# A change to a kernel

A Trainium2 kernel in raw Bass. Each change is traced through the code before it is run; then its result is given, and at the end why.

## The inputs

From the reference program:

~~~python
kernel_name = 'mk_recurrent_d1_jaxref_r4_5720d6'
~~~

The reference program's inputs, by name, type and shape:

~~~text
L0_attn_x: float32 [2, 2048, 256]
L0_attn_Ws: float32 [16, 256]
L0_attn_bs: float32 [16]
L0_attn_Wi: float32 [16, 256]
L0_attn_bi: float32 [16]
L0_attn_Wo: float32 [256, 16]
L0_attn_bo: float32 [256]
L0_attn_Wg: float32 [256, 256]
L0_attn_bg: float32 [256]
L0_attn_ln_w: float32 [256]
L0_attn_ln_b: float32 [256]
L0_attn_A: float32 [16, 16]
L0_ffn_input_ids: int32 [2, 128]
L0_ffn_gate_w: float32 [16, 256]
L0_ffn_gate_b: float32 [16]
L0_ffn_w13: float32 [16, 256, 256]
L0_ffn_w2: float32 [16, 256, 128]
L0_ffn_w13_s: float32 [256, 256]
L0_ffn_w2_s: float32 [256, 128]
~~~

## The kernel

This version passes the check below. Parts that the changes do not touch are left out, as marked.

~~~python
import concourse.bass as bass
from concourse import mybir
from contextlib import ExitStack
import numpy as np
PHASE_TILES = (12, 8, 12)
GROUP_TILES = (4, 4, 4, 8, 4, 4, 4)
EXPERTS, CHOICES, TILES = 16, 4, 32
FULL_FIRST = PHASE_TILES[0] * CHOICES - EXPERTS + 1
FULL_SECOND = (PHASE_TILES[0] + PHASE_TILES[1]) * CHOICES - 2 * EXPERTS + 1
MAIN_PAGES = TILES * CHOICES
PAGES = MAIN_PAGES + EXPERTS
def recurrent_gated_moe(nc: bass.Bass, x, w13t, w2t, router_wt, router_b, gate_wt, gate_b_row, state_wt, input_wt,
                        state_b, input_b, rec_at, out_wt, out_b_row, ln_w, ln_b, out, x_slots, y_slots,
                        h_states):
    f32, f16, bf16, i32, u32 = (mybir.dt.float32, mybir.dt.float16, mybir.dt.bfloat16, mybir.dt.int32,
                                mybir.dt.uint32)
    ALU, ACT, AX = mybir.AluOpType, mybir.ActivationFunctionType, mybir.AxisListType
    P = 128
    T, D = x.shape
    KD = D // P
    NT = T // P
    E = router_wt.shape[2]
    N = rec_at.shape[0]
    F = w2t.shape[0]
# ... lines 25 to 27 left out
    BT = 4
    NB = NT // BT
# ... lines 30 to 43 left out
    PAIRS = [*range(E, E + OPEN_AT, 2), *range(0, E, 2), *range(E + OPEN_AT, PAGES, 2)]
    NPAIR = len(PAIRS)
# ... lines 46 to 60 left out
    WG, W2 = KD * 2 * F, D
# ... lines 62 to 65 left out
    SLOTS = 3
# ... lines 67 to 72 left out
    STEPS = (WARM, L)
    VL = 8
    ROOT_GUESS, ROOT_STEPS = float(0x5F3759DF), 3
# ... lines 76 to 81 stand in the diff
    FIN_RING = 3
    XF_RING = 2
    XM_RING = 2
# ... lines 85 to 88 left out
    HEAD_FIRST = [sum(6 if a in TURN_AT else 4 for a in range(b)) for b in range(NB + 1)]
    PER_HEAD_STEP, PER_HALF_SCATTER, PER_HALF_GATHER = 1.4, 1.65, 1.3
    HEAD_FREE = 3
    HEAD_SCATTERS = HEAD_FREE + int(HEAD_FIRST[NB] * PER_HEAD_STEP)
    SCATTER_HALF, GATHER_HALF = 5, 74
    ctx = ExitStack()
    with ctx:
        def sb(name, shape, dt=f32):
            return ctx.enter_context(nc.sbuf_tensor(name, shape, dt))
        def sem(name):
            return ctx.enter_context(nc.semaphore(name))
        w_all = sb("w_all", [P, E, WE], f16)
        w_shared = sb("w_shared", [P, WE], f16)
        mix_sb = sb("mix_sb", [P, NT, D])
        sh_hT = sb("sh_hT", [P, 2, T], f16)
        xn_parts = sb("xn_parts", [P, XN_RING, BT, 2, D], f16)
# ... lines 105 to 109 left out
        H_rows = x_flat[:, 0:T // 2].bitcast(f16)
# ... lines 111 to 113 left out
        H_p = x_flat[:, r_at + 3 * BW:r_at + 4 * BW].bitcast(f16).rearrange("p (i c j) -> p i c j", i=2, j=L)
        u_tok = x_flat[:, r_at + BW:r_at + 2 * BW].rearrange("p (i g n) -> p i g n", i=BT, g=G)
        x_m = x_flat[:, r_at:r_at + XM_RING * FT * D].rearrange("p (r n d) -> p r n d", r=XM_RING, n=FT)
        f_at = r_at + XM_RING * FT * D
        x_fin = x_flat[:, f_at:f_at + XF_RING * FT * D].rearrange("p (r n d) -> p r n d", r=XF_RING, n=FT)
# ... lines 119 to 125 stand in the diff
        xT_at = [mix_sb[:, (b + 1) * BT:(b + 2) * BT, :].rearrange("p n d -> p (n d)") for b in range(NB - 1)]
        xT_at.append(y_ring[:, :, :, :].rearrange("p r b d -> p (r b d)")[:, 0:BT * D])
# ... lines 128 to 138 stand in the diff
            at[0] += width
            assert at[0] <= 6 * D
            v = v if dt is f32 else v.bitcast(dt)
            return v.rearrange(pattern, **dims) if pattern else v
        gate_f = scratch_of(KD * D, "p (k d) -> p k d", k=KD)
        state_f = scratch_of(2 * KD * N, "p (i k n) -> p i k n", i=2, k=KD)
        state_rep = scratch_of(KD * G * N, "p (k g n) -> p k g n", k=KD, g=G)
        state_sum = scratch_of(KD * N, "p (k n) -> p k n", k=KD)
        state_w = scratch_of(KD * N, "p (k n) -> p k n", k=KD)
        lnb_rep = scratch_of(KD * P, "p (k m) -> p k m", k=KD)
# ... lines 149 to 156 left out
        ident_f, ident_h = sb("ident_f", [P, P]), sb("ident_h", [P, P], f16)
        shift_f = sb("shift_f", [P, P])
        before_h, ones_h = sb("before_h", [P, P], f16), sb("ones_h", [P, P], f16)
        ones_col = sb("ones_col", [P, 1])
        zero_h = sb("zero_h", [P, 2 * D], f16)
        zero_e = sb("zero_e", [P, E])
        lnw_sb, lnb_sb = sb("lnw_sb", [P, KD]), sb("lnb_sb", [P, KD])
        router_f, rs_p = sb("router_f", [P, KD, E]), sb("rs_p", [P, 2, KD, RS], f16)
        router_bias = sb("router_bias", [P, E])
        gate_p = sb("gate_p", [P, 2, KD, D], f16)
# ... lines 167 to 170 left out
        bias_part = sb("bias_part", [1, 3, D], f16)
        outw_f, outw_c, outw_rows = sb("outw_f", [P, D]), sb("outw_c", [P, D], f16), sb("outw_rows", [P, D], f16)
# ... lines 173 to 179 left out
        idx_h = sb("idx_h", [P, GT, TOPK], f16)
        iota_e, open_row = sb("iota_e", [P, E], f16), sb("open_row", [P, E])
        place = sb("place", [P, 2])
        chosen = sb("chosen", [P, NT, TOPK, E], f16)
        chosen_2 = sb("chosen_2", [P, GT, 2, E], f16)
        chosen_any = sb("chosen_any", [P, NT, E], f16)
# ... lines 186 to 197 left out
        passed_h = sb("passed_h", [P, 1], f16)
# ... lines 199 to 205 left out
        bank = [ctx.enter_context(nc.psum_tensor(f"bank{i}", [P, 512], f32)) for i in range(8)]
        TP, ROUTE, SG, SU, GATE = [bank[0], bank[1]], [bank[2], bank[6]], bank[4], bank[5], bank[7]
        GATES = [GATE, bank[3]]
        RANK_BANK = [bank[3], bank[1], bank[7]]
# ... lines 210 to 216 stand in the diff
        ys_view = y_slots.rearrange("(b p) d -> p b d", p=P)
        def routed(n, part, tiles=1):
# ... lines 219 to 221 left out
        SCAN = bank[6]
# ... lines 223 to 245 left out
        x_slotted = [sem(f"x_slotted{b}") for b in range(NB)]
        xb_in = [sem(f"x_block_in{i}") for i in range(XB_RING)]
        y_out = [sem(f"y_out{i}") for i in range(YS_RING)]
# ... lines 249 to 258 left out
        x_lo, xT_lo, choose_step, any_done, page_step, slot_step = (
            sem("x_lo"), sem("xT_lo"), sem("choose_step"), sem("any_done"), sem("page_step"), sem("slot_step"))
        slots_made, passed_step, passed_int, experts_step = (sem("slots_made"), sem("passed_step"), sem("passed_int"),
                                                             sem("experts_step"))
        w_lo, sh_hidden, sh_lo, gate_pre = sem("w_lo"), sem("sh_hidden"), sem("sh_lo"), sem("gate_pre")
# ... lines 264 to 267 left out
        u_scaled, scan_carry, flag_step, h_lo_state = (sem("u_scaled"), sem("scan_carry"), sem("flag_step"),
                                                       sem("h_lo_state"))
        q_low_done = sem("q_low_done")
        pair_hidden, pair_lo, pair_hT = sem("pair_hidden"), sem("pair_lo"), sem("pair_hT")
        mix_gated, mix_done, combined, product, summed = (sem("mix_gated"), sem("mix_done"), sem("combined"),
                                                          sem("product"), sem("summed"))
# ... lines 274 to 287 stand in the diff
            eng.wait_ge(s, 1)
            eng.sem_inc(s, -1)
# ... lines 290 to 298 left out
        UNIT_PAIR = tuple(40 + 10 * c // 3 for c in range(10))
# ... lines 300 to 305 left out
        UNIT_SLOT = {SLOTS * p: c for c, p in enumerate(UNIT_PAIR)}
        MIX_SLOT = {93 + 6 * c: c for c in range(NU)}
        def mix_place(slot, offset):
            return MIX_SLOT.get(slot - offset)
# ... lines 310 to 313 left out
                    return p, at_ // 3 * 2 + at_ % 3
            return None
# ... lines 316 to 322 stand in the diff
            return [(k, j) for j in range(FT) for k in range(TOPK)]
        def xb_at(n):
            return (n + XB_SHIFT) % XB_RING
        def under(n):
            first, width = xb_at(n) * PW // 2, PW // 2
            stages = range(first // WH, (first + width - 1) // WH + 1)
            return [max(w for w in range(E + 1) if w % STAGES == i) for i in stages]
        def y_landed(n):
            return 16 * (n // YS_RING + 1)
        block = ctx.enter_context(nc.Block())
        @block.sync
        def _(eng):
# ... lines 335 to 344 left out
            def fill(s, first, end):
                rows = x_slots[first * P:end * P, :].rearrange("(p b) w -> p b w", p=P)
# ... lines 347 to 360 left out
            for b in range(X_RING, NB):
# ... lines 362 to 371 left out
            def load_blocks(n):
                b = PAIRS[n]
# ... lines 374 to 380 stand in the diff
                if n == PHASE_PAIR[2]:
# ... lines 382 to 388 stand in the diff
                eng.dma_start(ys_view[:, b:b + 2, :], y_ring[:, n % YS_RING, :, :]).then_inc(y_out[n % YS_RING], 16)
            def load_x_again(c):
# ... lines 391 to 414 left out
            def beside(slot):
# ... lines 416 to 422 left out
                    load_x_again(c)
                if (c := unit_place(slot, STORE)) is not None:
# ... lines 425 to 433 stand in the diff
                beside(SLOTS * n + 1)
                beside(SLOTS * n + 2)
            store_y(NPAIR - 1)
            for c in range(len(UNIT_PAIR), NU):
# ... lines 438 to 446 left out
        def _(eng):
            for t in (zero_h[:, :], ident_h[:, :], ident_f[:, :], shift_f[:, :], rec_bd[:, :], zero_e[:, :]):
# ... lines 449 to 457 left out
            for j, (t, base) in enumerate(((ident_h, 0), (ident_f, 0), (shift_f, N))):
# ... lines 459 to 466 left out
            def head_step(i):
                b = max(b for b in range(NB) if HEAD_FIRST[b] <= i)
# ... lines 469 to 475 left out
                elif at_ == 1:
                    eng.wait_ge(sh_up_u, b + 1)
                elif at_ == 2:
                    eng.wait_ge(gate_mm, 2 * b + 1)
                elif at_ == 3 and b in TURN_AT:
                    eng.wait_ge(logits, TURN_AT[b] + 1)
# ... lines 482 to 491 stand in the diff
                elif i >= HEAD_SCATTERS:
                    half_pair(SCATTER_HALF + int((i - HEAD_SCATTERS) / PER_HALF_SCATTER))
            def beside_gather(i):
                h = GATHER_HALF + int(i / PER_HALF_GATHER)
                if h <= 2 * NPAIR:
                    half_pair(h)
            def slot_x(s):
                for n in range(TILE0[s], TILE0[s] + PHASE_TILES[s]):
# ... lines 500 to 504 left out
                    for k in range(TOPK):
                        beside_scatter(n * TOPK + k)
                        eng.indirect_dma_start(
                            out=x_slots,
# ... lines 509 to 511 left out
            def gather_y(c):
                r = c % FIN_RING
                if c == 0 or READY_PAIR[c] > READY_PAIR[c - 1]:
                    for n in range(READY_PAIR[c] - YS_RING, READY_PAIR[c]):
                        eng.wait_ge(y_out[n % YS_RING], y_landed(n))
                if c == 0:
                    for b in range(NB):
# ... lines 519 to 531 left out
            eng.wait_ge(x_normed, NB)
# ... lines 533 to 536 left out
        def _(eng):
            def transposed(s, src_of, n, signal):
                tb = TP[s][:, :].bitcast(f16)
                for j in range(n):
                    t = eng.transpose(tb[:, j * P:(j + 1) * P], src_of(j), ident_h[:, :])
                t.then_inc(signal, 1)
            def x_transpose_part(b, part):
                s, made, taken = b % XN_RING, (x_hi, x_lo)[part], (xT_hi, xT_lo)[part]
                eng.wait_ge(made, b + 1)
                if b == NB - 1 and part == 1:
# ... lines 547 to 554 left out
            def route_batch(b):
                order = [(pa, pw, k) for k in range(KD) for pa in range(2) for pw in range(2)]
                eng.wait_ge(xT_hi, b + 1)
                eng.wait_ge(xT_lo, b + 1)
                if b:
                    eng.wait_ge(scored, b)
# ... lines 561 to 567 left out
            def rank(g):
# ... lines 569 to 571 left out
                if g == SECOND_GROUP:
                    eng.wait_ge(xT_lo, NB - 1)
# ... lines 574 to 606 left out
            def bias_products():
# ... lines 608 to 615 left out
                for k in range(KD):
                    mm = eng.matmul(GATE[:, 0:D], lnb_rep[:, k, :], gate_f[:, k, :], start=k == 0, stop=k == KD - 1)
                mm.then_inc(gate_b_mm, 1)
            def gates(b, half):
                if b == 0 and half == 0:
                    eng.wait_ge(gate_w_step, KD + 2)
                    eng.wait_ge(gate_b_step, 2)
                    eng.wait_ge(state_b_step, 2)
                elif b == 0:
# ... lines 625 to 627 left out
                else:
                    eng.wait_ge(gate_pre, 2 * b - 1 + half)
                for i2 in range(2):
                    i = half * 2 + i2
                    steps = [(k, pz, pw) for k in range(KD) for pz, pw in SPLIT3]
# ... lines 633 to 636 left out
            def shared_up(b):
# ... lines 638 to 642 left out
                for half, bk, signal in ((0, SG, sh_up_g), (1, SU, sh_up_u)):
                    steps = [(k, px, pw) for k in range(KD) for px, pw in SPLIT3]
                    for j, (k, px, pw) in enumerate(steps):
                        at_w = pw * WH + (2 * k + half) * F
                        mm = eng.matmul(bk[:, :], w_shared[:, at_w:at_w + F], xT[b][:, px, k, :], start=j == 0,
# ... lines 648 to 653 left out
            eng.wait_ge(state_step, KD + 4)
# ... lines 655 to 664 left out
            for b in range(NB):
# ... lines 666 to 676 left out
                if b < NB - 1:
# ... lines 678 to 687 left out
                    expert_value[b0 + i] = v
            def weights_of(b, first, end):
# ... lines 690 to 711 stand in the diff
                        load_experts(b)
# ... lines 713 to 739 stand in the diff
            def u_transpose():
                eng.wait_ge(u_scaled, 2)
                eng.wait_ge(diagonal, 2)
                eng.wait_ge(gate_pre, 2 * NB)
# ... lines 744 to 780 left out
            def out_mix(c):
# ... lines 782 to 786 left out
                for j in range(FT):
                    n = c * FT + j
                    mm = eng.matmul(SP[0][:, j * D:(j + 1) * D], H_rows[0:HK, n * P:(n + 1) * P], outw_rows[0:HK, :],
                                    start=True, stop=True)
                mm.then_inc(mix_mm, 1)
            def shared_down(c):
                if c == 0:
# ... lines 794 to 796 left out
                    eng.wait_ge(sh_hi, NB)
                    eng.wait_ge(sh_lo, NB)
                else:
                    eng.wait_ge(combined, FT * (TOPK * (c - 1) + 1))
                for j in range(FT):
                    n = c * FT + j
                    for i, (ph, pw) in enumerate(SPLIT3):
                        mm = eng.matmul(SP[1][:, j * D:(j + 1) * D], sh_hT[:, ph, n * P:(n + 1) * P],
                                        w_shared[:, pw * WH + WG:pw * WH + WG + W2], start=i == 0, stop=i == 2)
                mm.then_inc(sh_down, 1)
            def beside(slot):
# ... lines 808 to 822 left out
                if (c := mix_place(slot, 0)) is not None:
                    out_mix(c)
# ... lines 825 to 847 stand in the diff
        def _(eng):
            def norm_stats(b):
# ... lines 850 to 886 left out
            def x_low(b):
                s = b % XN_RING
                eng.wait_ge(x_hi, b + 1)
                eng.tensor_tensor(xn_parts[:, s, :, 1, :], xn_f[:, b % 2, :, :], xn_parts[:, s, :, 0, :],
                                  ALU.subtract).then_inc(x_lo, 1)
            def x_transposed(b):
                eng.wait_ge(x_t, 2 * b + 2)
                eng.tensor_copy(xT[b][:, 1, :, :], TP[1][:, :].bitcast(f16).rearrange("p (k t) -> p k t", k=KD))\
                    .then_inc(xT_lo, 1)
            def choose_scores(g):
                nt, at_ = GROUP_TILES[g], GRP_STEPS[g]
                r = slice(GRP0[g], GRP0[g] + nt)
                eng.wait_ge(scored, (GRP0[g] + nt - 1) // BT + 1)
# ... lines 900 to 937 left out
            def pages_first():
# ... lines 939 to 952 left out
                eng.scalar_tensor_tensor(out=first_row[:, :], in0=end, scalar=float(P), in1=full_rows[:, :], op0=ALU.mult,
                                         op1=ALU.subtract).then_inc(page_step, 1)
            def room_first():
                eng.wait_ge(page_step, 7)
                eng.scalar_tensor_tensor(out=room[0][:, :], in0=full_rows[:, :], scalar=float(P), in1=count_cols(0),
                                         op0=ALU.add, op1=ALU.subtract).then_inc(page_step, 1)
                eng.wait_ge(page_step, 8)
                eng.scalar_tensor_tensor(out=row_at[0][:, :], in0=open_row[:, :], scalar=float(P), in1=room[0][:, :],
                                         op0=ALU.add, op1=ALU.subtract).then_inc(page_step, 1)
            def pages_second():
# ... lines 963 to 967 left out
                eng.tensor_tensor(over[:, :], count_cols(1), room[0][:, :], ALU.subtract).then_inc(page_step, 1)
# ... lines 969 to 976 left out
                eng.tensor_tensor(part[:, :], touched, full, ALU.subtract).then_inc(page_step, 1)
# ... lines 978 to 984 left out
                eng.tensor_tensor(start_1[:, :], end_full, full, ALU.subtract).then_inc(page_step, 1)
                eng.wait_ge(page_step, base + 10)
                eng.scalar_tensor_tensor(out=jump_1[:, :], in0=start_1[:, :], scalar=float(P), in1=room[0][:, :],
                                         op0=ALU.mult, op1=ALU.subtract).then_inc(page_step, 1)
                eng.tensor_tensor(jump_2[:, :], end_part, part[:, :], ALU.subtract).then_inc(page_step, 1)
                eng.wait_ge(page_step, base + 12)
                eng.tensor_tensor(jump_1[:, :], jump_1[:, :], row_at[0][:, :], ALU.subtract).then_inc(page_step, 1)
                eng.tensor_tensor(jump_2[:, :], jump_2[:, :], end_full, ALU.subtract).then_inc(page_step, 1)
                eng.wait_ge(page_step, base + 14)
                eng.tensor_scalar(jump_2[:, :], jump_2[:, :], float(P), None, ALU.mult).then_inc(page_step, 1)
            def room_second():
# ... lines 996 to 998 left out
                eng.scalar_tensor_tensor(out=room[1][:, :], in0=touched, scalar=float(P), in1=over[:, :], op0=ALU.mult,
                                         op1=ALU.subtract).then_inc(page_step, 1)
# ... lines 1001 to 1007 left out
            def pages_over(g):
# ... lines 1009 to 1011 left out
                eng.tensor_tensor(over[:, :], count_cols(i + 1), room[i][:, :], ALU.subtract).then_inc(page_step, 1)
# ... lines 1013 to 1018 left out
            def pages_placed(g):
# ... lines 1020 to 1025 left out
                eng.tensor_tensor(start_1[:, :], end, new, ALU.subtract).then_inc(page_step, 1)
                eng.wait_ge(page_step, base + 6)
                eng.scalar_tensor_tensor(out=jump_1[:, :], in0=start_1[:, :], scalar=float(P), in1=room[i][:, :],
                                         op0=ALU.mult, op1=ALU.subtract).then_inc(page_step, 1)
                eng.wait_ge(page_step, base + 7)
                eng.tensor_tensor(jump_1[:, :], jump_1[:, :], row_at[i][:, :], ALU.subtract).then_inc(page_step, 1)
            def room_left(g):
# ... lines 1033 to 1036 left out
                eng.scalar_tensor_tensor(out=room[i + 1][:, :], in0=new, scalar=float(P), in1=over[:, :], op0=ALU.mult,
                                         op1=ALU.subtract).then_inc(page_step, 1)
# ... lines 1039 to 1097 left out
            def weights_low(n):
# ... lines 1099 to 1101 left out
                eng.scalar_tensor_tensor(out=dst[:, WH:WE], in0=st, scalar=WS, in1=dst[:, 0:WH], op0=ALU.mult,
                                         op1=ALU.subtract).then_inc(w_lo, 1)
            def state_weights():
# ... lines 1105 to 1109 left out
                eng.tensor_copy(state_rep[:, :, :, :],
                                state_sum[:, :, None, :].to_broadcast([P, KD, G, N])).then_inc(state_step, 1)
# ... lines 1112 to 1114 left out
                eng.wait_ge(state_step, 2 + KD)
                eng.tensor_copy(rs_p[:, 0, :, E:RS], state_w[:, :, :]).then_inc(state_step, 1)
                eng.wait_ge(state_step, 3 + KD)
                eng.tensor_tensor(rs_p[:, 1, :, E:RS], state_w[:, :, :], rs_p[:, 0, :, E:RS],
                                  ALU.subtract).then_inc(state_step, 1)
            def gate_bias_rows():
                eng.wait_ge(lnb_in, 16)
                eng.tensor_copy(lnb_rep[:, :, :], lnb_sb[:, :, None].to_broadcast([P, KD, P])).then_inc(gate_b_step, 1)
            def gate_weights():
# ... lines 1124 to 1131 left out
                eng.wait_ge(gate_w_step, KD)
                eng.tensor_copy(gate_p[:, 0, :, :], gate_f[:, :, :]).then_inc(gate_w_step, 1)
                eng.wait_ge(gate_w_step, KD + 1)
                eng.tensor_tensor(gate_p[:, 1, :, :], gate_f[:, :, :], gate_p[:, 0, :, :], ALU.subtract).then_inc(gate_w_step, 1)
# ... lines 1136 to 1144 left out
            def out_bias():
                eng.wait_ge(ob_in, 16)
                eng.tensor_scalar(bias_f[:, :], bias_in[:, :], WS, None, ALU.mult).then_inc(out_b_step, 1)
                for j in range(3):
                    eng.wait_ge(out_b_step, 1 + 2 * j)
                    eng.tensor_copy(bias_part[:, j, :], bias_f[:, :]).then_inc(out_b_step, 1)
                    if j < 2:
                        eng.wait_ge(out_b_step, 2 + 2 * j)
                        eng.tensor_tensor(bias_f[:, :], bias_f[:, :], bias_part[:, j, :], ALU.subtract).then_inc(out_b_step, 1)
            def out_weights():
# ... lines 1155 to 1157 left out
                eng.scalar_tensor_tensor(out=outw_rows[2 * N:4 * N, :], in0=outw_f[2 * N:4 * N, :], scalar=WS,
                                         in1=outw_c[2 * N:4 * N, :], op0=ALU.mult, op1=ALU.subtract).then_inc(outw_step, 1)
                eng.tensor_copy(outw_rows[0:2 * N, :], outw_c[0:2 * N, :]).then_inc(outw_step, 1)
            def shared_hidden(b):
                eng.wait_ge(sh_up_u, b + 1)
                eng.wait_ge(sh_silu_done, b + 1)
                if b:
                    eng.wait_ge(sh_hi, b)
                    eng.wait_ge(sh_lo, b)
                eng.scalar_tensor_tensor(out=sh_h[:, :], in0=SU[:, :], scalar=DESCALE, in1=sh_silu[:, :],
                                         op0=ALU.mult, op1=ALU.mult).then_inc(sh_hidden, 1)
            def shared_low(b):
                eng.wait_ge(sh_hi, b + 1)
                eng.tensor_tensor(sh_hT[:, 1, b * BW:(b + 1) * BW], sh_h[:, :], sh_hT[:, 0, b * BW:(b + 1) * BW],
                                  ALU.subtract).then_inc(sh_lo, 1)
            def gates(b, half):
# ... lines 1174 to 1183 left out
                last.then_inc(gate_pre, 1)
            def u_ratio(h):
                eng.wait_ge(logits, NB // 2 * (h + 1))
                eng.wait_ge(x_normed, NB)
                eng.wait_ge(ratio_step, 3 * NG)
                g0, g1 = h * G // 2, (h + 1) * G // 2
                eng.tensor_tensor(u_tok[:, :, g0:g1, :].rearrange("p i g n -> p g i n"),
                                  routed(h * NHALF, 1, NHALF).rearrange("p (g i) n -> p g i n", i=BT),
                                  z_ratio[:, h * NHALF:(h + 1) * NHALF].rearrange("p (g i) -> p g i", i=BT)[:, :, :, None]
                                  .to_broadcast([P, G // 2, BT, N]), ALU.mult).then_inc(u_scaled, 1)
# ... lines 1194 to 1196 left out
            eng.scalar_tensor_tensor(out=rs_p[:, 1, :, 0:E], in0=router_f[:, :, :], scalar=WS,
                                     in1=rs_p[:, 0, :, 0:E], op0=ALU.mult, op1=ALU.subtract).then_inc(router_split, 1)
# ... lines 1199 to 1313 left out
            def state_parts():
                eng.wait_ge(h_hi_state, 1)
                eng.scalar_tensor_tensor(out=H_p[:, 1, :, :], in0=H[1][:, :, :], scalar=XS, in1=H_p[:, 0, :, :],
# ... lines 1317 to 1323 stand in the diff
                eng.scalar_tensor_tensor(out=h_sb[:, n % 2, 0:nb, :], in0=gv[:, 0:nb, F:2 * F], scalar=DESCALE,
                                         in1=silu_sb[:, n % 2, 0:nb, :], op0=ALU.mult, op1=ALU.mult).then_inc(pair_hidden, 1)
# ... lines 1326 to 1340 stand in the diff
                eng.tensor_scalar(x_m[:, r, 1, :], x_m[:, r, 1, :], rstd2[:, 0, n:n + 1], q_bias[:, n:n + 1], ALU.mult,
                                  ALU.add).then_inc(q_low_done, 1)
            def out_gate(c):
                tiles = mix_sb[:, c * FT:(c + 1) * FT, :].rearrange("p n d -> p (n d)")
                eng.wait_ge(mix_mm, c + 1)
                if c == 0:
                    eng.wait_ge(gate_done, 2 * NB)
                eng.scalar_tensor_tensor(out=tiles, in0=tiles, scalar=1.0, in1=SP[0][:, :], op0=ALU.add,
# ... lines 1349 to 1356 left out
            def combine(c, k):
# ... lines 1358 to 1362 left out
                for j in range(FT):
# ... lines 1364 to 1368 left out
                    eng.scalar_tensor_tensor(out=acc, in0=fin_y[:, r, j, k, :], scalar=topk_w[:, n, k:k + 1],
                                             in1=SP[1][:, j * D:(j + 1) * D] if k == 0 else acc, op0=ALU.mult,
                                             op1=ALU.add).then_inc(combined, 1)
            LAST = NU - 1
            def combine_last(j, k):
# ... lines 1374 to 1381 left out
                eng.scalar_tensor_tensor(out=acc, in0=fin_y[:, r, j, k, :], scalar=topk_w[:, n, k:k + 1],
                                         in1=acc if k else SP[1][:, j * D:(j + 1) * D], op0=ALU.mult,
# ... lines 1384 to 1404 left out
            def beside(slot):
# ... lines 1406 to 1455 left out
                if (c := unit_place(slot, PRODUCT)) is not None:
                    multiply(c)
# ... lines 1458 to 1464 stand in the diff
                if (step := scan_place(SLOTS * n + 1)) is not None:
                    scan_sum(*step)
                if n + 1 < NPAIR:
                    pair_up(n + 1)
# ... lines 1469 to 1476 stand in the diff
                    if in_tail(c, 1 + k):
                        combine(c, k)
# ... lines 1479 to 1496 left out
        def _(eng):
# ... lines 1498 to 1511 left out
            def x_norm_values(b):
                eng.wait_ge(scale_step, SCALE_STEPS * (b // 2 + 1))
                if b >= 2:
                    eng.wait_ge(x_lo, b - 1)
# ... lines 1516 to 1520 left out
            def x_high(b):
# ... lines 1522 to 1524 left out
                eng.activation(xn_parts[:, b % XN_RING, :, 0, :], xn_f[:, b % 2, :, :], ACT.Copy).then_inc(x_hi, 1)
# ... lines 1526 to 1528 left out
            def x_transposed(b):
                eng.wait_ge(x_t, 2 * b + 1)
                if b == NB - 3:
                    eng.wait_ge(state_step, KD + 4)
                    eng.wait_ge(state_b_step, 2)
                    eng.wait_ge(gate_w_step, KD + 2)
                    eng.wait_ge(gate_b_step, 3)
                eng.activation(xT[b][:, 0, :, :], TP[0][:, :].bitcast(f16).rearrange("p (k t) -> p k t", k=KD),
                               ACT.Copy).then_inc(xT_hi, 1)
            def x_low_transposed(b):
                eng.wait_ge(x_t, 2 * b + 2)
                eng.activation(xT[b][:, 1, :, :], TP[1][:, :].bitcast(f16).rearrange("p (k t) -> p k t", k=KD),
                               ACT.Copy).then_inc(xT_lo, 1)
            def route_batch(b):
                eng.wait_ge(logits, b + 1)
                eng.activation(scores[:, b * BT:(b + 1) * BT, :], routed(b * BT, 0, BT), ACT.Tanh,
                               scale=0.5 * DESCALE).then_inc(scored, 1)
            def weights_high(n):
# ... lines 1547 to 1549 left out
                eng.activation(dst[:, 0:WH], w_stage[:, i, :], ACT.Copy, scale=WS).then_inc(w_hi, 1)
            def shared_up(b):
# ... lines 1552 to 1554 left out
                eng.activation(sh_silu[:, :], SG[:, :], ACT.Silu, scale=DESCALE).then_inc(sh_silu_done, 1)
            def shared_hidden(b):
                eng.wait_ge(sh_hidden, b + 1)
                eng.activation(sh_hT[:, 0, b * BW:(b + 1) * BW], sh_h[:, :], ACT.Copy).then_inc(sh_hi, 1)
            def gates(b, half):
                n = b * BT + half * 2
                eng.wait_ge(gate_pre, 2 * b + half + 1)
# ... lines 1562 to 1576 left out
            for b in range(NB):
# ... lines 1578 to 1589 left out
                if b < NB - 1:
# ... lines 1591 to 1604 left out
            def general_recurrence():
                v = differs(eng)
                with eng.If(v != 0):
                    with eng.Fori(0, PASSES):
                        for j in range(L):
# ... lines 1610 to 1644 stand in the diff
                eng.wait_ge(xm_in[r], 16 * (c // XM_RING + 1))
                eng.activation(x_m[:, r, 0, :], x_m[:, r, 0, :], ACT.Identity, bias=q_bias[:, n:n + 1],
                               scale=rstd2[:, 0, n:n + 1]).then_inc(q_done, 1)
# ... lines 1648 to 1651 left out
            def beside(slot):
# ... lines 1653 to 1663 left out
                if slot == PARTS:
                    eng.wait_ge(flag_step, 3)
                    eng.activation(H_p[:, 0, :, :], H[1][:, :, :], ACT.Copy, scale=XS).then_inc(h_hi_state, 1)
                if (c := mix_place(slot, 0)) is not None:
                    quiet_x(c)
# ... lines 1669 to 1680 stand in the diff
                if n < NPAIR:
# ... lines 1682 to 1689 stand in the diff
            for j in range(FT):
                s = fin_sum[:, (NU - 1) % FIN_RING, j, :]
                eng.wait_ge(combined, TOPK * (FT * (NU - 1) + j + 1))
                eng.activation(s, s, ACT.Silu, scale=1.0 / WS).then_inc(silu_done, 1)
def kernel(**inputs):
# ... lines 1695 to 1697 left out
    P = 128
    B, S, D = a["L0_attn_x"].shape
# ... lines 1700 to 1703 left out
    n_e, gu, _ = w13.shape
    n = a["L0_attn_A"].shape[0]
    arrays = {
        "x": a["L0_attn_x"].reshape(B * S, D),
        "w13t": w13.reshape(n_e, gu, D // P, P).transpose(3, 0, 2, 1).reshape(P, n_e, (D // P) * gu),
# ... lines 1709 to 1727 left out
    x_slots = nc.dram_tensor("x_slots", (PAGES * P, 2 * D), mybir.dt.float16, kind="Internal").ap()
    y_slots = nc.dram_tensor("y_slots", (PAGES * P, D), mybir.dt.float32, kind="Internal").ap()
    h_states = nc.dram_tensor("h_states", (P, B * S // (P // n) * 2), mybir.dt.float16, kind="Internal").ap()
    recurrent_gated_moe(nc, *args, out, x_slots, y_slots, h_states)
    r = run_bass_kernel_spmd(nc, [arrays], core_ids=[0])
    return r.results[0]["out"].reshape(B, S, D)
~~~

## The check

Each version is built for the chip and then run in the instruction-level simulator with its race detector on. The run must end, and the outputs must be finite and agree with the reference within bounds. A version can fail by a data race, a semaphore race, a deadlock, NaN or inf, wrong values, a read of memory that it has not written, or a refusal by the build. The simulator fills memory that was never written with NaN and refuses most reads of bytes that still belong to an earlier tile.

## Change 1, to the kernel above

~~~diff
--- before.py
+++ after.py
@@ -76,6 +76,9 @@
     SCALE_STEPS = 6 + 3 * ROOT_STEPS
     X_RING, XN_RING = 4, 6
     XB_RING, YS_RING, AHEAD = 6, 5, 5
+    H_BEHIND, DOWN_BEHIND = 1, 3
+    PASSES_OF_PAIRS = NPAIR + DOWN_BEHIND
+    UP_BANKS, INNER_RING = 4, 4
     XB_SHIFT = 2
     FT = 2
     NU = NT // FT
@@ -119,7 +122,7 @@
         PW = 2 * 2 * D
         xn_f = sb("xn_f", [P, 2, BT, D])
         xn_flat = xn_f[:, :, :, :].rearrange("p r b d -> p (r b d)")
-        xg_T = xn_flat[:, 0:PW].bitcast(f16).rearrange("p (s w) -> p s w", s=2)
+        h_parts = xn_flat[:, 0:PW].bitcast(f16).rearrange("p (s b i f) -> p s b i f", s=INNER_RING, b=2, i=2)
         silu_sb = xn_flat[:, PW:PW + 4 * F].rearrange("p (s b f) -> p s b f", s=2, b=2)
         h_sb = xn_flat[:, PW + 4 * F:PW + 8 * F].rearrange("p (s b f) -> p s b f", s=2, b=2)
         y_ring = sb("y_ring", [P, YS_RING, 2, D])
@@ -128,11 +131,11 @@
         xT = [v.bitcast(f16).rearrange("p (i k t) -> p i k t", i=2, k=KD) for v in xT_at]
         w_stage = sb("w_stage", [P, STAGES, WH])
         st_flat = w_stage[:, :, :].rearrange("p s w -> p (s w)")
-        x_blk = st_flat[:, 0:XB_RING * PW // 2].bitcast(f16).rearrange("p (r b w) -> p r b w", r=XB_RING, b=2)
+        x_blk = st_flat[:, 0:XB_RING * PW // 2].bitcast(f16).rearrange("p (r i k t) -> p r i k t", r=XB_RING, i=2, k=KD)
         sh_silu = sb("sh_silu", [P, BW])
         sh_h = sb("sh_h", [P, BW])
-        h_parts = sh_h[:, :].bitcast(f16).rearrange("p (s b i f) -> p s b i f", s=2, b=2, i=2)
-        hT_sb = sh_silu[:, :].bitcast(f16).rearrange("p (s b i f) -> p s b i f", s=2, b=2, i=2)
+        hT_at = [v[:, :].bitcast(f16).rearrange("p (s b i f) -> p s b i f", s=2, b=2, i=2)[:, s]
+                 for v in (sh_silu, sh_h) for s in range(2)]
         scratch, at = mix_sb[:, NT - 6:NT, :].rearrange("p n d -> p (n d)"), [0]
         def scratch_of(width, pattern=None, dt=f32, **dims):
             v = scratch[:, at[0]:at[0] + width]
@@ -210,7 +213,8 @@
         RANK_SETS = 3
         AT_COUNT, AT_EXPERTS = 192, 256
         EXPERT_BANK = [bank[3], bank[7], bank[7]]
-        GU, HT, YP, SP = [bank[2], bank[3]], bank[4], bank[5], [bank[6], bank[7]]
+        GU, YP, SP = [bank[2], bank[3], bank[0], bank[4]], [bank[5], bank[1]], [bank[6], bank[7]]
+        HT = [b[:, :].bitcast(f16)[:, 0:4 * P] for b in GU]
         x_view = x.rearrange("(n p) d -> p n d", p=P)
         o_view = out.rearrange("(n p) d -> p n d", p=P)
         xs_view = x_slots.rearrange("(b p) w -> p b w", p=P)
@@ -274,14 +278,14 @@
         x_normed, x_hi, xT_hi, scored = sem("x_normed"), sem("x_hi"), sem("xT_hi"), sem("scored")
         w_hi, sh_silu_done, sh_hi, gate_done = sem("w_hi"), sem("sh_silu_done"), sem("sh_hi"), sem("gate_done")
         u_made, tanh_done, h_hi_state = sem("u_made"), sem("tanh_done"), sem("h_hi_state")
-        pair_xT, pair_silu, pair_hi, pair_y = sem("pair_xT"), sem("pair_silu"), sem("pair_hi"), sem("pair_y")
+        pair_silu, pair_hi, pair_y = sem("pair_silu"), sem("pair_hi"), sem("pair_y")
         q_done, silu_done = sem("q_done"), sem("silu_done")
         x_t, logits, ranked, counted, experts_mm = (sem("x_t"), sem("logits"), sem("ranked"), sem("counted"),
                                                     sem("experts_mm"))
         sh_up_g, sh_up_u, gate_mm, u_t = sem("sh_up_g"), sem("sh_up_u"), sem("gate_mm"), sem("u_t")
         state_b_mm, gate_b_mm = sem("state_b_mm"), sem("gate_b_mm")
         scan_mm, flag_mm, mix_mm, sh_down = sem("scan_mm"), sem("flag_mm"), sem("mix_mm"), sem("sh_down")
-        pair_t, pair_gu, pair_ht, pair_down = sem("pair_t"), sem("pair_gu"), sem("pair_ht"), sem("pair_down")
+        pair_gu, pair_ht, pair_down = sem("pair_gu"), sem("pair_ht"), sem("pair_down")
         fb_sum, fb_state, fb_next, fb_copied, fb_end_act, fb_end_dve = (
             sem(f"fb_{k}") for k in ("sum", "state", "next", "copied", "end_act", "end_dve"))
         def take(eng, s):
@@ -316,7 +320,7 @@
         def unit_place(slot, offset):
             return UNIT_SLOT.get(slot - offset)
         def in_tail(c, offset):
-            return c >= len(UNIT_PAIR) or SLOTS * UNIT_PAIR[c] + offset >= SLOTS * (NPAIR + 2)
+            return c >= len(UNIT_PAIR) or SLOTS * UNIT_PAIR[c] + offset >= SLOTS * PASSES_OF_PAIRS
         def tile_order(c):
             if c < NU - 1:
                 return [(k, j) for k in range(TOPK) for j in range(FT)]
@@ -374,7 +378,7 @@
                 if n < XB_RING:
                     eng.wait_ge(w_lo, max(under(n)) + 1)
                 if n >= XB_RING:
-                    eng.wait_ge(pair_t, n - XB_RING + 1)
+                    eng.wait_ge(pair_gu, n - XB_RING + 1)
                 if n in PHASE_PAIR:
                     for batch in PHASE_BATCHES[PHASE_PAIR.index(n)]:
                         eng.wait_ge(x_slotted[batch], 16 * TOPK * BT)
@@ -382,7 +386,8 @@
                     eng.wait_ge(filled[0], 16)
                     eng.wait_ge(filled[1], 16 * FILLED_AHEAD[1])
                     eng.wait_ge(filled[2], 16 * (FILLED_AHEAD[2] - FILLED_AHEAD[1]))
-                eng.dma_start(x_blk[:, xb_at(n), :, :], xs_view[:, b:b + 2, :]).then_inc(xb_in[n % XB_RING], 16)
+                eng.dma_start_transpose(x_blk[:, xb_at(n), :, :, :].rearrange("p i k t -> p (i k) t"),
+                                        x_slots[b * P:(b + 2) * P, :]).then_inc(xb_in[n % XB_RING], 16)
             def store_y(n):
                 b = PAIRS[n]
                 eng.wait_ge(pair_y, n + 1)
@@ -425,9 +430,9 @@
                     store_out(c)
             for n in range(AHEAD):
                 load_blocks(n)
-            for n in range(NPAIR + 2):
-                if n >= 3:
-                    store_y(n - 3)
+            for n in range(PASSES_OF_PAIRS):
+                if n >= DOWN_BEHIND + 1:
+                    store_y(n - DOWN_BEHIND - 1)
                 if n + AHEAD < NPAIR:
                     load_blocks(n + AHEAD)
                 beside(SLOTS * n)
@@ -482,10 +487,13 @@
                 elif at_ >= 3:
                     eng.wait_ge(gate_mm, 2 * b + 2)
             def half_pair(h):
+                m = h // 2
                 if h % 2:
-                    eng.wait_ge(pair_gu, h // 2 - 1)
+                    eng.wait_ge(pair_silu, m - 1)
+                elif m >= DOWN_BEHIND + 4:
+                    eng.wait_ge(pair_y, m - DOWN_BEHIND - 3)
                 else:
-                    eng.wait_ge(pair_t, h // 2)
+                    eng.wait_ge(pair_hidden, m - 2)
             def beside_scatter(i):
                 if HEAD_FREE <= i < HEAD_SCATTERS:
                     head_step(int((i - HEAD_FREE) / PER_HEAD_STEP))
@@ -690,22 +698,20 @@
                 if b < E:
                     return w_all[:, b, first:end]
                 return w_all[:, bass.ds(expert_value[b], 1), first:end]
-            def pair_x(n):
+            def pair_up(n):
+                gu = GU[n % UP_BANKS]
                 eng.wait_ge(xb_in[n % XB_RING], 16 * (n // XB_RING + 1))
-                if n >= 2:
-                    eng.wait_ge(pair_xT, n - 1)
+                if n >= UP_BANKS:
+                    eng.wait_ge(pair_hT, n - UP_BANKS + 1)
                 elif n == 0:
+                    eng.wait_ge(scored, NB)
+                    eng.wait_ge(u_scaled, 1)
+                elif n == 1:
+                    eng.wait_ge(gate_pre, 2 * NB)
+                elif n == 2:
                     eng.wait_ge(xT_hi, NB)
                 else:
-                    eng.wait_ge(xT_lo, NB)
-                transposed(n % 2, lambda j: x_blk[:, xb_at(n), j // 4, (j % 4) * P:(j % 4 + 1) * P], 8, pair_t)
-            def pair_up(n):
-                gu = GU[n % 2]
-                eng.wait_ge(pair_xT, n + 1)
-                if n >= 2:
-                    eng.wait_ge(pair_hidden, n - 1)
-                elif n == 1:
-                    eng.wait_ge(gate_pre, 2 * NB)
+                    eng.wait_ge(sh_silu_done, NB)
                 for j in range(2):
                     b = PAIRS[n] + j
                     if b >= E and b % VL == 0:
@@ -713,27 +719,27 @@
                     steps = [(k, px, pw) for k in range(KD) for px, pw in SPLIT3]
                     for i, (k, px, pw) in enumerate(steps):
                         mm = eng.matmul(
-                            gu[:, j * 2 * F:(j + 1) * 2 * F],
-                            xg_T[:, n % 2, ((j * 2 + px) * KD + k) * P:((j * 2 + px) * KD + k + 1) * P],
+                            gu[:, j * 2 * F:(j + 1) * 2 * F], x_blk[:, xb_at(n), px, k, j * P:(j + 1) * P],
                             weights_of(b, pw * WH + k * 2 * F, pw * WH + (k + 1) * 2 * F),
                             start=i == 0, stop=i == len(steps) - 1)
                 mm.then_inc(pair_gu, 1)
             def pair_h(n):
-                tb = HT[:, :].bitcast(f16)
                 eng.wait_ge(pair_lo, n + 1)
-                if n:
-                    eng.wait_ge(pair_hT, n)
                 for q in range(4):
-                    t = eng.transpose(tb[:, q * P:(q + 1) * P], h_parts[:, n % 2, q // 2, q % 2, :], ident_h[:, :])
+                    t = eng.transpose(HT[n % UP_BANKS][:, q * P:(q + 1) * P], h_parts[:, n % INNER_RING, q // 2, q % 2, :],
+                                      ident_h[:, :])
                 t.then_inc(pair_ht, 1)
             def pair_y_down(n):
+                yp, hT = YP[n % 2], hT_at[n % INNER_RING]
                 eng.wait_ge(pair_hT, n + 1)
-                if n:
-                    eng.wait_ge(pair_y, n)
+                if n >= 2:
+                    eng.wait_ge(pair_y, n - 1)
+                elif n == 1:
+                    eng.wait_ge(xT_lo, NB)
                 for j in range(2):
                     for i, (ph, pw) in enumerate(SPLIT3):
                         mm = eng.matmul(
-                            YP[:, j * D:(j + 1) * D], hT_sb[:, n % 2, j, ph, :],
+                            yp[:, j * D:(j + 1) * D], hT[:, j, ph, :],
                             weights_of(PAIRS[n] + j, pw * WH + WG, pw * WH + WG + W2),
                             start=i == 0, stop=i == 2)
                 mm.then_inc(pair_down, 1)
@@ -825,23 +831,17 @@
                 if (c := unit_place(slot, 0)) is not None:
                     shared_down(c)
             gates(NB - 1, 1)
-            pair_x(0)
-            pair_x(1)
-            eng.wait_ge(scored, NB)
-            eng.wait_ge(u_scaled, 1)
             pair_up(0)
-            for n in range(NPAIR + 2):
-                if n + 2 < NPAIR:
-                    pair_x(n + 2)
+            for n in range(PASSES_OF_PAIRS):
                 beside(SLOTS * n)
                 if n + 1 < NPAIR:
                     pair_up(n + 1)
                 beside(SLOTS * n + 1)
-                if 1 <= n <= NPAIR:
-                    pair_h(n - 1)
+                if 0 <= n - H_BEHIND < NPAIR:
+                    pair_h(n - H_BEHIND)
                 beside(SLOTS * n + 2)
-                if n >= 2:
-                    pair_y_down(n - 2)
+                if n >= DOWN_BEHIND:
+                    pair_y_down(n - DOWN_BEHIND)
             for c in range(len(UNIT_PAIR), NU):
                 shared_down(c)
         @block.vector
@@ -1317,7 +1317,7 @@
                                          op0=ALU.mult, op1=ALU.subtract).then_inc(h_lo_state, 1)
             def pair_up(n):
                 nb = 2
-                gv = GU[n % 2][:, :].rearrange("p (b f) -> p b f", b=2)
+                gv = GU[n % UP_BANKS][:, :].rearrange("p (b f) -> p b f", b=2)
                 eng.wait_ge(pair_silu, n + 1)
                 if n >= 2:
                     eng.wait_ge(pair_lo, n - 1)
@@ -1326,15 +1326,14 @@
             def pair_split(n):
                 nb = 2
                 eng.wait_ge(pair_hi, n + 1)
-                eng.tensor_tensor(h_parts[:, n % 2, 0:nb, 1, :], h_sb[:, n % 2, 0:nb, :], h_parts[:, n % 2, 0:nb, 0, :],
-                                  ALU.subtract).then_inc(pair_lo, 1)
+                eng.tensor_tensor(h_parts[:, n % INNER_RING, 0:nb, 1, :], h_sb[:, n % 2, 0:nb, :],
+                                  h_parts[:, n % INNER_RING, 0:nb, 0, :], ALU.subtract).then_inc(pair_lo, 1)
             def pair_h(n):
-                w = 4 * P
                 eng.wait_ge(pair_ht, n + 1)
-                if n >= 2:
-                    eng.wait_ge(pair_down, n - 1)
-                eng.tensor_copy(hT_sb[:, n % 2, :, :, :].rearrange("p b i f -> p (b i f)")[:, 0:w],
-                                HT[:, :].bitcast(f16)[:, 0:w]).then_inc(pair_hT, 1)
+                if n >= INNER_RING:
+                    eng.wait_ge(pair_down, n - INNER_RING + 1)
+                eng.tensor_copy(hT_at[n % INNER_RING].rearrange("p b i f -> p (b i f)"),
+                                HT[n % UP_BANKS]).then_inc(pair_hT, 1)
             def quiet_x(c):
                 r, n = c % XM_RING, c * FT + 1
                 eng.wait_ge(xm_in[r], 16 * (c // XM_RING + 1))
@@ -1458,7 +1457,7 @@
                 if (c := unit_place(slot, ADD)) is not None:
                     add_x(c)
             pair_up(0)
-            for n in range(NPAIR + 2):
+            for n in range(PASSES_OF_PAIRS):
                 if (step := scan_place(SLOTS * n)) is not None:
                     scan_sum(*step)
                 beside(SLOTS * n)
@@ -1469,8 +1468,8 @@
                 if n < NPAIR:
                     pair_split(n)
                 beside(SLOTS * n + 1)
-                if 1 <= n <= NPAIR:
-                    pair_h(n - 1)
+                if 0 <= n - H_BEHIND < NPAIR:
+                    pair_h(n - H_BEHIND)
                 beside(SLOTS * n + 2)
             for c in range(len(UNIT_PAIR) - 1, NU - 1):
                 for k in range(TOPK - 1):
@@ -1610,35 +1609,27 @@
                             take(eng, fb_sum)
                             eng.activation(H[1][:, :, j], SCAN[:, 0:C], ACT.Tanh).then_inc(fb_state, 1)
                     take(eng, fb_end_act)
-            def pair_x(n):
-                w = 8 * P
-                eng.wait_ge(pair_t, n + 1)
-                if n >= 2:
-                    eng.wait_ge(pair_gu, n - 1)
-                else:
-                    eng.wait_ge(x_lo, NB)
-                eng.activation(xg_T[:, n % 2, 0:w], TP[n % 2][:, :].bitcast(f16)[:, 0:w], ACT.Copy).then_inc(pair_xT, 1)
             def pair_up(n):
                 nb = 2
-                gv = GU[n % 2][:, :].rearrange("p (b f) -> p b f", b=2)
+                gv = GU[n % UP_BANKS][:, :].rearrange("p (b f) -> p b f", b=2)
                 eng.wait_ge(pair_gu, n + 1)
                 if n >= 2:
                     eng.wait_ge(pair_hidden, n - 1)
+                elif n == 0:
+                    eng.wait_ge(x_lo, NB)
                 eng.activation(silu_sb[:, n % 2, 0:nb, :], gv[:, 0:nb, 0:F], ACT.Silu, scale=DESCALE).then_inc(pair_silu, 1)
             def pair_split(n):
                 nb = 2
                 eng.wait_ge(pair_hidden, n + 1)
-                if n >= 2:
-                    eng.wait_ge(pair_ht, n - 1)
-                elif n == 0:
-                    eng.wait_ge(sh_lo, NB)
-                eng.activation(h_parts[:, n % 2, 0:nb, 0, :], h_sb[:, n % 2, 0:nb, :], ACT.Copy).then_inc(pair_hi, 1)
+                if n >= INNER_RING:
+                    eng.wait_ge(pair_ht, n - INNER_RING + 1)
+                eng.activation(h_parts[:, n % INNER_RING, 0:nb, 0, :], h_sb[:, n % 2, 0:nb, :], ACT.Copy).then_inc(pair_hi, 1)
             def pair_y_out(n):
                 nb = 2
                 eng.wait_ge(pair_down, n + 1)
                 if n >= YS_RING:
                     eng.wait_ge(y_out[n % YS_RING], y_landed(n - YS_RING))
-                eng.activation(y_ring[:, n % YS_RING, 0:nb, :].rearrange("p b d -> p (b d)"), YP[:, 0:nb * D],
+                eng.activation(y_ring[:, n % YS_RING, 0:nb, :].rearrange("p b d -> p (b d)"), YP[n % 2][:, 0:nb * D],
                                ACT.Copy).then_inc(pair_y, 1)
             def quiet_x(c):
                 r, n = c % XM_RING, c * FT
@@ -1669,12 +1660,8 @@
                 if (c := unit_place(slot, SILU)) is not None:
                     silu(c)
             gates(NB - 1, 1)
-            pair_x(0)
-            pair_x(1)
             pair_up(0)
-            for n in range(NPAIR + 2):
-                if n + 2 < NPAIR:
-                    pair_x(n + 2)
+            for n in range(PASSES_OF_PAIRS):
                 beside(SLOTS * n)
                 if n + 1 < NPAIR:
                     pair_up(n + 1)
@@ -1682,8 +1669,8 @@
                     pair_split(n)
                 beside(SLOTS * n + 1)
                 beside(SLOTS * n + 2)
-                if n >= 2:
-                    pair_y_out(n - 2)
+                if n >= DOWN_BEHIND:
+                    pair_y_out(n - DOWN_BEHIND)
             for c in range(len(UNIT_PAIR) - 1, NU - 1):
                 if in_tail(c, SILU):
                     silu(c)
~~~

### Trace

1. Hunks in order.
 - Constants: `H_BEHIND, DOWN_BEHIND = 1, 3`, `PASSES_OF_PAIRS`, `UP_BANKS, INNER_RING = 4, 4`.
 - `xg_T` goes; `h_parts` moves into `xn_flat`, four slots.
 - `x_blk` becomes (r i k t); `hT_at` is four views over `sh_silu` and `sh_h`.
 - PSUM: `GU` on banks 2, 3, 0, 4; `YP` on 5, 1; `HT` overlays `GU`.
 - Semaphores `pair_xT`, `pair_t` go.
 - `in_tail` limit changes.
 - SP: slot release by `pair_gu`; load by `dma_start_transpose`; one pass later `store_y`.
 - GpSimd: `half_pair` waits.
 - PE: `pair_x` gone; `pair_up`, `pair_h`, `pair_y_down` and the loop altered.
 - DVE and ACT: matching rings and waits.

2. Sizes. A GU bank has 512 fp32 as two 2F parts, so F=128. YP has two D parts, so D=256, KD=2, PW=1024, BW=512. PAGES=144, NPAIR=72, passes=75. `h_parts`: 1024 fp32 is 2048 f16 = 4·2·2·128. `silu_sb` and `h_sb` fill 1024..2047 of `xn_flat`, unchanged. `x_blk` slot: 1024 f16 = 2·2·256, so t=256. `hT_at`: each of `sh_silu`, `sh_h` gives 1024 f16, two slots of 512. All fit.

3. Does the DMA transpose give the old operand? The source `x_slots[b * P:(b + 2) * P, :]` is [256, 512] f16; the destination is [128, 4, 256]. Old chunk order was `(j * 2 + px) * KD + k`, so row column (px·2+k)·128+p. The new stationary `x_blk[:, xb_at(n), px, k, j * P:(j + 1) * P]` picks the same chunk and page j. The Trainium skill's DMA page wants HWDGE, two-byte dtype, SBUF destination and a partition multiple of 16; SP, f16, SBUF and 256 rows meet that. The same page warns of silent corruption from two transposing streams; only SP issues transposes in the printed lines. How the builder takes the three-dimensional destination is not printed.

4. x_blk reuse. `load_blocks(n)` waits `pair_gu >= n-5`, so pair n-6's matmuls, now the direct readers, are complete. n=6 waits 1; n=71 waits 66. Initial loads wait `w_lo` over unchanged byte ranges. DRAM waits on `x_slotted` and `filled` remain.

5. PE formerly met `xb_in[1]` before `pair_up(0)`, through `pair_x(1)`. Can pair 0 now read weights whose `w_lo` is not yet known? WH=768, so slot 2 lies over stage 1 alone and slot 3 over stage 2. `pair_up(0)` thus loses a possible one-weight-later `w_lo` bound. It keeps `u_scaled >= 1`, a DVE signal, and `load_experts`. The DVE order of `weights_low` against `u_ratio` and the body of `load_experts` are left out, so this stays a risk with no fault visible.

6. GU banks, first use. Pair 0, bank 2: `scored` NB and `u_scaled` 1, as before. Pair 1, bank 3: `gate_pre` 2·NB. Pair 2, bank 0 (TP[0], read by ACT `x_transposed`): `xT_hi` NB. Pair 3, bank 4 (SG, read by ACT `shared_up`): `sh_silu_done` NB. Pair 3 is issued in pass 2, after `pair_h(0)` in pass 1, so most of the old chain into bank 4 is present too.

7. GU banks, steady state. `pair_up(n)` waits `pair_hT >= n-3`, so pair n-4's transposes were copied out. For n=40 that is 37, pair 36, the same bank 0+. Between, `pair_h(n)` writes f16 transposes into the bank that held gu(n). Is gu still being read? `pair_lo` n+1 follows `pair_hi`, which follows `pair_hidden`, which follows `pair_silu`; both readers are done. DVE copies after `pair_ht`. The transposes are unit-step with even counts at 4-byte starts, so each element keeps its place under the PSUM page's rule; the next group opens with `start=i == 0`.

8. YP. n=0 writes bank 5 (SU), read by DVE `shared_hidden(7)`. `shared_low(7)` waits `sh_hi` 8, which ACT raises after `sh_hidden` 8, so DVE has seen that read end before pair work, and `pair_hT` 1 carries it. n=1 writes bank 1 (TP[1]): `xT_lo` NB. From n=2, `pair_y >= n-1`: n=71 needs 70, pair 69 evacuated from the same bank. ACT reads `YP[n % 2]`.

9. SBUF first writes. ACT's `pair_up(0)` takes over the `x_lo` NB wait that `pair_x` carried, before `silu_sb` and later `h_parts` write over `xn_f`. DVE's own `h_sb` write is ordered after its x_low reads by its `pair_silu` 1 wait, which ACT raises behind that `x_lo` NB wait; the reads themselves followed `x_hi`. The dropped `sh_lo` wait protected `h_parts` in `sh_h`; that buffer is now `hT_at[2..3]`, written by DVE in `pair_h(2)`, after the `sh_hi` 8 wait for ACT's read and, for the read in DVE's own `shared_low(7)`, behind its `pair_ht` wait, since those transposes waited for a later `pair_lo` of DVE. `hT_at[0]` on `sh_silu` is as before.

10. Ring reuse. `h_parts`: ACT waits `pair_ht >= n-3`, so pair n-4 was transposed, which also implies DVE's read ended. `hT_at`: DVE waits `pair_down >= n-3`, pair n-4 consumed. `h_sb` and `silu_sb` stay two deep with `pair_lo >= n-1` and `pair_hidden >= n-1`. Each matches its ring.

11. Deadlock across PE, ACT, DVE at pass n=40. PE `pair_up(41)` needs `pair_hT` 38, made by DVE in pass 38. `pair_h(39)` needs `pair_lo` 40, pass 39. `pair_y_down(37)` needs `pair_hT` 38. ACT `pair_y_out(37)` follows PE pass 40; DVE `pair_h(39)` needs `pair_ht` 40, PE pass 40, and `pair_down` 36, PE pass 38. No cycle. Last pass 74: down(71), y_out(71); SP stores 70 in the loop and 71 after.

12. GpSimd pacing. h=5 waits `pair_silu` 1, where before it was `pair_gu` 1. h=48, m=24: `pair_y` 18 is pair 17, PE pass 20; the old `pair_t` 24 was pass 21. m=72 waits 66. With SP held at a phase load, y_ring still has room: loading 24 is tried in pass 19 after `store_y(15)`, so y up to pair 20 may land. PHASE_PAIR is left out, but the new waits come no later in pass terms than the old even ones.

13. Tail. The limit moves from 222 to 225 and every loop runs to slot 224, so a unit step goes either beside or in the tail, once. Last unit slot base 210; READY_PAIR is left out, and its y arrives one pass later. Gathers for unit 0 begin at half 74 (pair 37) against use at pair 40.

14. Weighing. No printed line leaves an access unordered. The riskiest new access is `pair_h` writing transposes into the GU bank of the same pair, closed by `eng.wait_ge(pair_lo, n + 1)`. Remaining doubts are the builder's handling of the transpose destination, the weight bound of step 5, and unseen bank users. A pass is the forecast.

Verdict before the run: it passes the check (chance of passing: 75 in 100).

### Result

The version passed the check. It also gave the right result on a Trainium2 chip.

## Why change 1 passed

A near version failed with a data race:

~~~text
PsumBankConflict: PSUM bank conflict (core 0): PE WRITE(bank4) and the earlier DVE READ(bank4) both use PSUM bank 4, partitions 0-31, and nothing orders them: the earlier instruction is DVE instruction #441 and engine PE is only synchronized with DVE instructions through #440.
Prior Instruction I-10536 : DVE TensorCopy wait:S[pair_down]>=1 out=[dt.float16@sh_silu_set:[[1024, 128], [1, 512]]] in=[dt.float16@bank4_set:[[1024, 128], [1, 512]]]  update:S[pair_hT]++1
[cut]
~~~

From that version to this one (the hunks that bear on the fault; one other is left out):

~~~diff
--- before.py
+++ after.py
@@ -77,7 +77,7 @@
     X_RING, XN_RING = 4, 6
     XB_RING, YS_RING, AHEAD = 6, 5, 5
-    H_BEHIND, DOWN_BEHIND = 2, 4
+    H_BEHIND, DOWN_BEHIND = 1, 3
     PASSES_OF_PAIRS = NPAIR + DOWN_BEHIND
-    UP_BANKS, INNER_RING = 3, 4
+    UP_BANKS, INNER_RING = 4, 4
     XB_SHIFT = 2
     FT = 2
@@ -214,6 +214,6 @@
         AT_COUNT, AT_EXPERTS = 192, 256
         EXPERT_BANK = [bank[3], bank[7], bank[7]]
-        GU, HT, YP, SP = [bank[2], bank[3], bank[0]], bank[4], [bank[5], bank[1]], [bank[6], bank[7]]
-        HT_of = [HT[:, :].bitcast(f16)[:, s * 4 * P:(s + 1) * 4 * P] for s in range(2)]
+        GU, YP, SP = [bank[2], bank[3], bank[0], bank[4]], [bank[5], bank[1]], [bank[6], bank[7]]
+        HT = [b[:, :].bitcast(f16)[:, 0:4 * P] for b in GU]
         x_view = x.rearrange("(n p) d -> p n d", p=P)
         o_view = out.rearrange("(n p) d -> p n d", p=P)
@@ -703,5 +703,5 @@
                 eng.wait_ge(xb_in[n % XB_RING], 16 * (n // XB_RING + 1))
                 if n >= UP_BANKS:
-                    eng.wait_ge(pair_hidden, n - UP_BANKS + 1)
+                    eng.wait_ge(pair_hT, n - UP_BANKS + 1)
                 elif n == 0:
                     eng.wait_ge(scored, NB)
@@ -724,8 +726,6 @@
             def pair_h(n):
                 eng.wait_ge(pair_lo, n + 1)
-                if n >= 2:
-                    eng.wait_ge(pair_hT, n - 1)
                 for q in range(4):
-                    t = eng.transpose(HT_of[n % 2][:, q * P:(q + 1) * P], h_parts[:, n % INNER_RING, q // 2, q % 2, :],
+                    t = eng.transpose(HT[n % UP_BANKS][:, q * P:(q + 1) * P], h_parts[:, n % INNER_RING, q // 2, q % 2, :],
                                       ident_h[:, :])
                 t.then_inc(pair_ht, 1)
@@ -1334,5 +1334,5 @@
                     eng.wait_ge(pair_down, n - INNER_RING + 1)
                 eng.tensor_copy(hT_at[n % INNER_RING].rearrange("p b i f -> p (b i f)"),
-                                HT_of[n % 2]).then_inc(pair_hT, 1)
+                                HT[n % UP_BANKS]).then_inc(pair_hT, 1)
             def quiet_x(c):
                 r, n = c % XM_RING, c * FT + 1
~~~

The easiest place to break is a PSUM bank that PE writes while DVE still copies from it. In the near version all transposes of `pair_h` went to bank 4, halved by `HT_of[n % 2]`, and `pair_h(n)` waited only for `pair_hT` to reach n-1, which covers pair n-2. The copy of pair n-1, from the other half of the same bank, stayed unordered.

The message shows such a copy: DVE reading bank 4 under `S[pair_down]>=1`. Since that wait is `n - INNER_RING + 1`, it is pair 4's copy. The PE write is likely `pair_h(5)`, whose wait of 4 covers copies only through pair 3.

The rule stands in the message and on the Trainium skill's PSUM page: accesses of two engines to one bank and quadrant must be ordered, even at disjoint columns.

Here `HT = [b[:, :].bitcast(f16)[:, 0:4 * P] for b in GU]` puts adjacent pairs in different banks. Within a pair's bank, `eng.wait_ge(pair_lo, n + 1)` places the transposes after both readers of the matmul result. The next PE writer of that bank is `pair_up(n+4)`, held by `eng.wait_ge(pair_hT, n - UP_BANKS + 1)` until pair n's copy has completed.

The trace in hindsight. The forecast was right. Step 7 decided it: it orders both transitions inside a shared GU bank, by `pair_lo` before the transposes and by `pair_hT` before the next matmul.

Two details are false. Step 7 says "the same bank 0+"; pairs 36 and 40 use `GU[0]`, which is bank 2. Step 9 says "`hT_at[2..3]`, written by DVE in `pair_h(2)`"; that call writes slot 2 only, and `pair_h(3)` writes slot 3.

Step 5's `w_lo` bound, step 9's place of `shared_low(7)` in the DVE program, step 12's phase loads and step 13's gather timing rested on left-out lines. The result settles for this version that the builder takes the three-dimensional transpose destination and that unseen bank users cause no reported race.

To carry over. When transposes and their copies are pipelined through PSUM, check order per bank, not per column slice: a ring of halves in one bank still needs the previous pair's copy to finish before the next PE write.
